# A change to a kernel

A Trainium2 kernel in raw Bass. Each change is traced through the code before it is run; then its result is given, and at the end why.

## The inputs

From the reference program:

~~~python
kernel_name = 'mk_xattn_ffn_d1_seqx_r8_0ba293'
~~~

The reference program's inputs, by name, type and shape:

~~~text
x: float32 [32, 64, 512]
ctx_4096: float32 [32, 64, 512]
L0_xattn_Wq: float32 [64, 64]
L0_xattn_bq: float32 [64]
L0_xattn_Wk: float32 [64, 64]
L0_xattn_bk: float32 [64]
L0_xattn_Wv: float32 [64, 64]
L0_xattn_bv: float32 [64]
L0_xattn_Wo: float32 [64, 64]
L0_xattn_bo: float32 [64]
L0_ffn_gate_w: int32 [512, 1792]
L0_ffn_gate_z: int32 [4, 1792]
L0_ffn_gate_s: float32 [4, 1792]
L0_ffn_up_w: int32 [512, 1792]
L0_ffn_up_z: int32 [4, 1792]
L0_ffn_up_s: float32 [4, 1792]
L0_ffn_down_w: int32 [1792, 512]
L0_ffn_down_z: int32 [14, 512]
L0_ffn_down_s: float32 [14, 512]
~~~

## The kernel

This version passes the check below. Parts that the changes do not touch are left out, as marked.

~~~python
from contextlib import ExitStack
import concourse.bass as bass
from concourse import mybir
F32 = mybir.dt.float32
F32R = mybir.dt.float32r
I32 = mybir.dt.int32
ALU = mybir.AluOpType
ACT = mybir.ActivationFunctionType
AX_X = mybir.AxisListType.X
P = 128
EPS = 1e-5
def xattn_ffn(nc, x, ctx, Wq, bq, Wk, bk, Wv, bv, Wo, bo,
              gate_w, gate_z, gate_s, up_w, up_z, up_s, down_w, down_z, down_s, out):
    B, D, L = x.shape
    Lh = 64
    NC = L // P
    NT = B * D // P
    I = gate_w.shape[1]
    NG = L // P
    NI = I // P
    CT = 4
    NCH = NT // CT
    CR = CT * P
    NS = NCH * NI
    SCALE = 1.0 / Lh ** 0.5
    assert 2 * D == P and L == 512 and CT == NC == NG and NI % 2 == 0 and down_w.shape == (I, L)
    PRE = CT
    def step_at(q):
        n, r = (2 * (q // 8), q % 8) if q % 2 == 0 else (2 * ((q - 3) // 8) + 1, (q - 3) % 8)
        return (n, r // 2) if 0 <= n < NS else None
    def down_at(q):
        return divmod(q - LATE, NC) if 0 <= q - LATE < NC * NS else None
    LATE = 12
    PLACES = 4 * NS + LATE
    PER = 4 * NI
    burst_after = {1: ("SV", PRE)}
    x_after, y_after, ln1_after = {}, {}, {}
    for c in range(NCH - 1):
        q0, t0 = PER * c, CT * (c + 1)
        for i, (kind, j) in enumerate([("QK", 1), ("M", 0), ("SV", 1), ("QK", 2), ("MA", 1), ("SV", 2), ("QK", 3),
                                       ("MA", 2), ("SV", 3), ("QK", 4), ("MA", 3), ("A", 3), ("SV", 4)]):
            if t0 + j < NT:
                burst_after[q0 + 5 + 4 * i] = (kind, t0 + j)
        for j, q in enumerate((32, 44, 51, 55)):
            x_after[q0 + q] = t0 + j
        for j, q in ((1, 0), (2, 10), (3, 23), (4, 35)):
            if t0 + j < NT:
                ln1_after[q0 + q] = t0 + j
    for c in range(1, NCH):
        for i, q in enumerate((19, 20, 24, 31)):
            y_after[PER * c + q] = CT * (c - 1) + i
    qk_after = {q: t for q, (kind, t) in burst_after.items() if kind == "QK"}
    sv_after = {q: t for q, (kind, t) in burst_after.items() if kind == "SV"}
# ... lines 54 to 56 left out
    before = {k: p for p, k in zip([("M", PRE - 1)] + burst_seq, burst_seq)}
# ... lines 58 to 69 left out
    slot = {u: i for i, u in enumerate(ring)}
# ... lines 71 to 75 left out
    pieces.append(("d", 0, NI // 2 - 1))
    piece_at = {p: k for k, p in enumerate(pieces)}
    NP = len(pieces)
    ZR = 2
    EARLY = 6
    piece_after = {q: EARLY + i for i, q in enumerate((7, 10, 12, 15, 19, 21, 24, 27, 31, 33, 36, 38, 43, 44, 47))}
    half_after = {q + 1: k for q, k in piece_after.items()}
    assert len(piece_after) == NP - EARLY
    def by_vector(k):
        return k >= EARLY and k % 2 == 0
    def ready(k):
        v = sum(by_vector(i) for i in range(k + 1))
        return v, k + 1 - v
    with ExitStack() as keep:
        def sem(name):
            return keep.enter_context(nc.semaphore(name))
        def sb(name, shape, dt=F32, stack=keep):
            return stack.enter_context(nc.sbuf_tensor(name, shape, dt))
# ... lines 94 to 97 left out
            wd_in = sb("wd_in", [P, NI, L], I32, s1)
        wgu = sb("wgu", [P, 2, NG, I], F32R)
        wd = sb("wd", [P, NI, L], F32R)
        yT0 = sb("yT0", [P, NC, CR])
        with ExitStack() as s2:
            z_in = sb("z_in", [P, ZR, 2 * CR], I32, s2)
        yT1 = sb("yT1", [P, NC, CR])
        yT = [yT0, yT1]
        with ExitStack() as s3:
            ctx_pre = sb("ctx_pre", [P, PRE, L], F32, s3)
        hr = sb("hr", [P, 2, 2, CR], F32R)
# ... lines 109 to 114 left out
        t_sb = sb("t_sb", [P, 2, CR])
        u_sb = sb("u_sb", [P, CR])
# ... lines 117 to 119 left out
        wraw = xn2[0:D, 0, 0:4 * D].rearrange("o (m i) -> o m i", m=4)
# ... lines 121 to 123 left out
        e_sb = sb("e_sb", [P, 2, NC, D])
        aT = sb("aT", [P, 2, 4 * D])
        ident = sb("ident", [P, P])
        wT = sb("wT", [P, 4, D])
        warm = sb("warm", [P, 1])
        bqk_in = sb("bqk_in", [P, 2, D])
        bqk = sb("bqk", [P, 2, NC, D])
# ... lines 131 to 144 left out
        banks = keep.enter_context(nc.psum_tensor("banks", [P, 8, 512], F32))
        G_BANK, U_BANK, RING_BANK = (0, 2), (1, 3), 4
        s_wsm, s_wsm2, s_bias, s_bx, s_bvo, s_sc, s_id, s_warm = (
            sem(n) for n in ("s_wsm", "s_wsm2", "s_bias", "s_bx", "s_bvo", "s_sc", "s_id", "s_warm"))
        s_x = [sem(f"s_xin{t}") for t in range(NT)]
        s_ctxp = [sem(f"s_ctxp{t}") for t in range(PRE)]
        s_ctx = [sem(f"s_ctx{i}") for i in range(2)]
        s_w = [sem(f"s_w{k}") for k in range(NP)]
        s_zp = [sem(f"s_zp{i}") for i in range(ZR)]
        s_dif, s_deqa, s_deqv = sem("s_dif"), sem("s_deqa"), sem("s_deqv")
        s_tr, s_wT, s_prep, s_scl = sem("s_tr"), sem("s_wT"), sem("s_prep"), sem("s_scl")
        s_st = [sem(f"s_st{m}") for m in range(2)]
# ... lines 157 to 162 left out
        s_qk, s_mx, s_sub, s_exp, s_sum, s_ri, s_p = (
            sem(n) for n in ("s_qk", "s_mx", "s_sub", "s_exp", "s_sum", "s_ri", "s_p"))
        s_v, s_aT, s_x1 = sem("s_v"), sem("s_aT"), sem("s_x1")
        s_full, s_free, s_xhi = sem("s_full"), sem("s_free"), sem("s_xhi")
# ... lines 167 to 170 left out
        s_tanh, s_gt, s_uf, s_h, s_hi, s_lo = (
            sem(n) for n in ("s_tanh", "s_gt", "s_uf", "s_h", "s_hi", "s_lo"))
        s_out = sem("s_out")
        def tiles(a):
            return a.rearrange("b d l -> (b d) l").rearrange("(t p) l -> p t l", p=P)
        xf, cf, of = tiles(x), tiles(ctx), tiles(out)
        def ctx_of(t):
            return ctx_pre[:, t, :] if t < PRE else ctx_sb[:, t % 2, :]
        def wait_ctx(eng, t):
            if t < PRE:
                eng.wait_ge(s_ctxp[t], 16)
            else:
                eng.wait_ge(s_ctx[t % 2], 16 * ((t - PRE) // 2 + 1))
        def pair(kind, t):
            if kind == "QK":
                return 0 if t <= PRE else 6
            return 2 if t < PRE and kind in "SA" else 6
        def blocks(bank):
            return banks[:, bank, :].rearrange("p (c r) -> p c r", c=NC)
        def unit_bank(u):
            return RING_BANK + slot[u] % 2
        def piece_of(gu, d, k):
            where, m, i = pieces[k]
            return gu[:, m, :, 2 * i * P:(2 * i + 2) * P] if where == "gu" else d[:, 2 * i:2 * i + 2, :]
        def piece_z(k):
            zt = z_in[:, k % ZR, :]
            return zt.rearrange("p (g n) -> p g n", g=NG if pieces[k][0] == "gu" else 2)
        def wait_weights(eng, k):
            v, a = ready(k)
            if v:
                eng.wait_ge(s_deqv, 2 * v)
            eng.wait_ge(s_deqa, a)
        def wait_zeros(eng, k):
            eng.wait_ge(s_zp[k % ZR], 16 * (k // ZR + 1))
        def flat(a):
            return a[:, :, :, :].rearrange("p m g t -> p (m g t)")
        block = keep.enter_context(nc.Block())
        @block.sync
        def _(sync):
            def load_x(t):
                sync.dma_start(x_sb[:, t, :], xf[:, t, :]).then_inc(s_x[t], 16)
            def load_ctx(t):
                if t < PRE:
                    sync.dma_start(ctx_pre[:, t, :], cf[:, t, :]).then_inc(s_ctxp[t], 16)
                    return
                if t >= PRE + 2:
                    sync.wait_ge(s_bV, t - 1)
                sync.dma_start(ctx_sb[:, t % 2, :], cf[:, t, :]).then_inc(s_ctx[t % 2], 16)
            def load_w(k):
                where, m, i = pieces[k]
                if where == "gu":
                    w = (gate_w, up_w)[m][:, 2 * i * P:(2 * i + 2) * P]
                else:
                    w = down_w[2 * i * P:(2 * i + 2) * P, :]
                sync.dma_start(piece_of(wgu_in, wd_in, k), w.rearrange("(g p) n -> p g n", p=P)).then_inc(s_w[k], 16)
            def load_zeros(k):
                where, m, i = pieces[k]
                if k >= ZR:
                    wait_weights(sync, k - ZR)
                if where == "gu":
                    z = (gate_z, up_z)[m][:, 2 * i * P:(2 * i + 2) * P]
                else:
                    z = down_z[2 * i:2 * i + 2, :]
                sync.dma_start(piece_z(k), z.partition_broadcast(P)).then_inc(s_zp[k % ZR], 16)
            CTX_AT = {EARLY + 1: PRE + 2, EARLY + 5: PRE + 3, EARLY + 9: PRE + 4, EARLY + 12: PRE + 5}
            load_x(0)
            sync.dma_start(wraw[:, 3, :], Wv).then_inc(s_wsm2, 16)
            load_ctx(0)
            sync.dma_start(wraw[:, 2, :], Wo).then_inc(s_wsm2, 16)
            load_x(1)
            sync.dma_start(s_raw[0:NG * NI, 0, :], gate_s.rearrange("g (t p) -> (g t) p", p=P)).then_inc(s_sc, 16)
            sync.dma_start(s_raw[NG * NI:2 * NG * NI, 0, :],
                           up_s.rearrange("g (t p) -> (g t) p", p=P)).then_inc(s_sc, 16)
            sync.dma_start(s_raw[0:NI * NC, 1, :], down_s.rearrange("g (t p) -> (g t) p", p=P)).then_inc(s_sc, 16)
            load_ctx(1)
            load_x(2)
# ... lines 247 to 263 left out
                if 4 <= k < 4 + NT - PRE - 2:
                    load_x(PRE - 2 + k)
            for c in range(1, NCH):
                for t in (CT * c + 6, CT * c + 7):
                    if t < NT:
                        load_ctx(t)
                for t in range(CT * (c - 1), CT * c):
                    sync.wait_ge(s_free, slot["Y", t] + 1)
                    sync.dma_start(of[:, t, :], x_sb[:, t, :]).then_inc(s_out, 16)
                for t in (CT * c + 8, CT * c + 9):
                    if t < NT:
                        load_ctx(t)
            for b in range(NC):
                sync.wait_ge(s_free, slot["YB", b] + 1)
                cols = slice(b * P, (b + 1) * P)
                sync.dma_start(of[:, NT - CT:, cols], x_sb[:, NT - CT:, cols]).then_inc(s_out, 16)
            sync.wait_ge(s_out, 16 * NT)
        @block.gpsimd
        def _(pool):
            pool.memset(ident[:, :], 0.0).then_inc(s_id, 1)
            pool.wait_ge(s_id, 1)
            pool.affine_select(out=ident[:, :], in_=ident[:, :], compare_op=ALU.not_equal, fill=1.0,
# ... lines 286 to 288 left out
                for m, v in enumerate((bv, bo)):
                    pool.dma_start(bvo[h * D:(h + 1) * D, m:m + 1],
                                   v.rearrange("(o a) -> o a", a=1)).then_inc(s_bvo, 16)
            pool.wait_ge(s_bias, 32)
            pool.tensor_copy(bqk[:, :, :, :], bqk_in[:, :, :].unsqueeze(2).to_broadcast([P, 2, NC, D])).then_inc(s_bx, 1)
            pool.wait_ge(s_id, 3)
            def rstd(m, t):
                pool.wait_ge(s_ve[m], t + 1)
                pool.tensor_tensor(rs[:, m, t:t + 1], ve[:, m, t:t + 1], power[:, :], ALU.pow).then_inc(s_rs[m], 1)
            def weigh(t):
                pool.wait_ge(s_ri, t + 1)
                e = e_sb[:, :, :, :].rearrange("p h c e -> p (h c) e")
                pool.tensor_tensor(e, e, ri[:, :].unsqueeze(2).to_broadcast([P, 2 * NC, D]), ALU.mult).then_inc(s_p, 1)
            def norm1(t):
                pool.wait_ge(s_nm[0], t + 1)
                pool.wait_ge(s_bQK, t - 1)
                pool.tensor_scalar(xn[:, t % 2, :], x_sb[:, t, :], rs[:, 0, t:t + 1], nm[:, 0, t:t + 1],
                                   ALU.mult, ALU.add).then_inc(s_xnp, 1)
            def norm2(t):
                pool.wait_ge(s_nm[1], t + 1)
                pool.wait_ge(s_full, slot["X", t - 2] + 1)
                pool.tensor_scalar(xn2[:, t % 2, :], x_sb[:, t, :], rs[:, 1, t:t + 1], nm[:, 1, t:t + 1],
                                   ALU.mult, ALU.add).then_inc(s_xn2p, 1)
            def less_zeros(k):
                pool.wait_ge(s_w[k], 16)
                wait_zeros(pool, k)
                pool.tensor_tensor(piece_of(wgu_in, wd_in, k), piece_of(wgu_in, wd_in, k), piece_z(k),
                                   ALU.subtract).then_inc(s_dif, 1)
            def product(n):
                h = t_sb[:, n % 2, :]
                pool.wait_ge(s_gt, n + 1)
                pool.wait_ge(s_uf, n + 1)
                pool.tensor_tensor(h, h, u_sb[:, :], ALU.mult).then_inc(s_h, 1)
            def high(n):
                pool.wait_ge(s_h, n + 1)
                if n >= 2:
                    pool.wait_ge(s_full, slot["D", n - 2, NC - 1] + 1)
                else:
                    pool.wait_ge(s_bV, PRE)
                pool.tensor_copy(hr[:, n % 2, 0, :], t_sb[:, n % 2, :]).then_inc(s_hi, 1)
            def low(n):
                pool.wait_ge(s_hi, n + 1)
                pool.tensor_tensor(hr[:, n % 2, 1, :], t_sb[:, n % 2, :], hr[:, n % 2, 0, :].bitcast(F32),
                                   ALU.subtract).then_inc(s_lo, 1)
            rstd(0, 0)
            rstd(0, 1)
            rstd(0, 2)
            for j in range(PRE):
                weigh(j)
                if j >= 1:
                    rstd(1, j - 1)
                if j + 3 <= PRE:
                    rstd(0, j + 3)
                less_zeros(j)
            rstd(1, PRE - 1)
            for k in range(PRE, EARLY):
                less_zeros(k)
            for q in range(PLACES):
                at = step_at(q)
                if at and at[1] == NG - 1:
                    product(at[0])
                    high(at[0])
                    low(at[0])
# ... lines 352 to 364 left out
        def _(act):
            def load(s, dst, src):
                act.dma_start(dst, src).then_inc(s, 16)
            act.wait_ge(s_warm, 1)
            act.activation(warm[:, :], warm[:, :], ACT.Exp)
            load(s_wsm, wraw[:, 0, :], Wq)
            load(s_wsm, wraw[:, 1, :], Wk)
            for m, v in enumerate((bq, bk)):
                load(s_bias, bqk_in[:, m, :], v.rearrange("(a o) -> a o", a=1).partition_broadcast(P))
            def normalise(dst, m, t):
                act.wait_ge(s_nm[m], t + 1)
                return act.activation(dst, x_sb[:, t, :], ACT.Identity, bias=nm[:, m, t:t + 1],
                                      scale=rs[:, m, t:t + 1])
            def norm1(t):
                if t >= 2:
                    act.wait_ge(s_bQK, t - 1)
                normalise(xn[:, t % 2, :], 0, t).then_inc(s_xn, 1)
            def norm2(t):
                if t < 2:
                    act.wait_ge(s_tr, t + 1)
                else:
                    act.wait_ge(s_full, slot["X", t - 2] + 1)
                normalise(xn2[:, t % 2, :], 1, t).then_inc(s_xn2, 1)
            def take_v(t):
                act.wait_ge(s_bV, t + 1)
                if t >= PRE:
                    act.wait_ge(s_bS, t + 1)
                if t >= 2:
                    act.wait_ge(s_bA, t - 1)
                act.activation(v_sb[:, t % 2, :, :], banks[:, 6:8, 256:512], ACT.Identity,
                               bias=bvo[:, 0:1]).then_inc(s_v, 1)
            def power_of(t):
                act.wait_ge(s_sub, t + 1)
                act.activation(e_sb[:, :, :, :], e_sb[:, :, :, :], ACT.Exp, scale=SCALE).then_inc(s_exp, 1)
            def take_a(t):
                act.wait_ge(s_bM, t + 1)
                if t >= 1:
                    act.wait_ge(s_bA, t)
                if t >= PRE:
                    act.wait_ge(s_x1, t)
                act.copy(aT[:, :, :], banks[:, 6:8, 0:256]).then_inc(s_aT, 1)
            def take_x(t):
                act.wait_ge(s_full, slot["X", t] + 1)
                c = t // CT
                if c >= 2:
                    act.wait_ge(s_U[1], 2 * NI * (c - 1))
                cols = slice(t % CT * P, (t % CT + 1) * P)
                act.copy(xT[:, c % 2, 0, :, cols], blocks(unit_bank(("X", t)))).then_inc(s_xhi, 1)
            def convert(k):
                act.wait_ge(s_dif, ready(k)[1])
                act.copy(piece_of(wgu, wd, k), piece_of(wgu_in, wd_in, k)).then_inc(s_deqa, 1)
            def rescale(n, g):
                it = n % NI
                for bank, full, done, m in ((G_BANK[n % 2], s_G, s_Gs, 0), (U_BANK[n % 2], s_U, s_Us, 1)):
                    act.wait_ge(full[n % 2], NG * (n // 2) + g + 1)
                    act.activation(banks[:, bank, :], banks[:, bank, :], ACT.Copy,
                                   scale=ratio[:, m, g, it:it + 1]).then_inc(done[n % 2], 1)
            def gate(n):
                it = n % NI
                act.wait_ge(s_G[n % 2], NG * (n // 2 + 1))
                if n >= 2:
                    act.wait_ge(s_lo, n - 1)
                act.activation(t_sb[:, n % 2, :], banks[:, G_BANK[n % 2], :], ACT.Tanh,
                               scale=half_g[:, it:it + 1]).then_inc(s_tanh, 1)
            def take_u(n):
                it = n % NI
                act.wait_ge(s_U[n % 2], NG * (n // 2 + 1))
                if n >= 1:
                    act.wait_ge(s_h, n)
                act.activation(u_sb[:, :], banks[:, U_BANK[n % 2], :], ACT.Copy,
                               scale=last_u[:, it:it + 1]).then_inc(s_uf, 1)
            norm1(0)
            norm1(1)
            act.wait_ge(s_bvo, 64)
            take_v(0)
            for j in range(PRE):
                power_of(j)
                if j + 2 <= PRE:
                    norm1(j + 2)
                if j >= 2:
                    take_x(j - 2)
                take_a(j)
                if j >= 1:
                    norm2(j - 1)
                if j + 1 < PRE:
                    take_v(j + 1)
                    convert(j)
            take_x(PRE - 2)
            norm2(PRE - 1)
            convert(PRE - 1)
            take_x(PRE - 1)
            for k in range(PRE, EARLY):
                convert(k)
            act.wait_ge(s_prep, 1)
            for q in range(PLACES):
                at = step_at(q)
                if at and at[1] < NG - 1:
                    rescale(*at)
                elif at:
                    gate(at[0])
                    take_u(at[0])
                if q in sv_after:
                    take_v(sv_after[q])
                if q - 3 in sv_after:
                    power_of(sv_after[q - 3])
                if q - 1 in mix_after:
                    take_a(mix_after[q - 1])
                if q in x_after:
                    take_x(x_after[q])
                if q - 2 in piece_after and not by_vector(piece_after[q - 2]):
                    convert(piece_after[q - 2])
        @block.tensor
        def _(pe):
            HALVES = [slice(i * D, (i + 1) * D) for i in range(2)]
            TURNS = [(0, 0), (0, 1), (1, 0), (1, 1)]
            def project(t):
                at = pair("QK", t)
                wait_ctx(pe, t)
                if t <= PRE:
                    pe.wait_ge(s_xn, t + 1)
                else:
                    pe.wait_ge(s_xnp, t - PRE)
                for m, src in enumerate((xn[:, t % 2, :], ctx_of(t))):
                    for c in range(NC):
                        for b, hp in TURNS:
                            r, k = HALVES[b], HALVES[hp]
                            h = 2 * c + hp
                            mm = pe.matmul(banks[k, at + b, (m * NC + c) * D:(m * NC + c + 1) * D],
                                           src[r, h * Lh:(h + 1) * Lh], wT[r, m, :], start=True, stop=True)
                mm.then_inc(s_bQK, 1)
            def score(t):
                at = pair("S", t)
                pe.wait_ge(s_qk, 2 * (t + 1))
                for c in range(NC):
                    for hp, b in TURNS:
                        r, o = HALVES[hp], HALVES[b]
                        mm = pe.matmul(banks[o, at + hp, c * D:(c + 1) * D], qkT[r, b, c * D:(c + 1) * D],
                                       qkT[r, b, (NC + c) * D:(NC + c + 1) * D], start=True, stop=True)
                mm.then_inc(s_bS, 1)
            def values(t):
                wait_ctx(pe, t)
                for b, g in TURNS:
                    r, o = HALVES[b], HALVES[g]
                    mm = pe.matmul(banks[o, 6 + b, 256:512], wT[r, 3, :], ctx_of(t)[r, g * 256:(g + 1) * 256],
                                   start=True, stop=True)
                mm.then_inc(s_bV, 1)
            def mix(t):
                pe.wait_ge(s_p, t + 1)
                for j in range(NC):
                    for b, g in TURNS:
                        r, o = HALVES[b], HALVES[g]
                        h = NC * g + j
                        mm = pe.matmul(banks[o, 6 + b, j * D:(j + 1) * D], e_sb[r, h % 2, h // 2, :], wT[r, 2, :],
                                       start=True, stop=True)
                mm.then_inc(s_bM, 1)
            def apply(t):
                at = pair("A", t)
                pe.wait_ge(s_aT, t + 1)
                pe.wait_ge(s_v, t + 1)
                for j in range(NC):
                    for g, b in TURNS:
                        r, o = HALVES[g], HALVES[b]
                        mm = pe.matmul(banks[o, at + g, 256 + j * Lh:256 + (j + 1) * Lh],
                                       aT[r, b, j * D:(j + 1) * D], v_sb[r, t % 2, b, j * Lh:(j + 1) * Lh],
                                       start=True, stop=True)
                mm.then_inc(s_bA, 1)
            def free_slot(u):
                if slot[u] >= 2:
                    pe.wait_ge(s_free, slot[u] - 1)
                return banks[:, unit_bank(u), :]
            def turn_x(t):
                bank = free_slot(("X", t))
                if t < PRE:
                    pe.wait_ge(s_xn2, t + 1)
                else:
                    pe.wait_ge(s_xn2p, t - PRE + 1)
                for g in range(NG):
                    mm = pe.transpose(bank[:, g * P:(g + 1) * P], xn2[:, t % 2, g * P:(g + 1) * P], ident[:, :])
                mm.then_inc(s_full, 1)
            def turn_y(t):
                c, i = divmod(t, CT)
                bank = free_slot(("Y", t))
                pe.wait_ge(s_free, slot["D", NI * (c + 1) - 1, NC - 1] + 1)
                for b in range(NC):
                    mm = pe.transpose(bank[:, b * P:(b + 1) * P], yT[c % 2][:, b, i * P:(i + 1) * P], ident[:, :])
                mm.then_inc(s_full, 1)
            def turn_last(b):
                bank = free_slot(("YB", b))
                pe.wait_ge(s_free, slot["D", NS - 1, b] + 1)
                for i in range(CT):
                    mm = pe.transpose(bank[:, i * P:(i + 1) * P], yT[(NCH - 1) % 2][:, b, i * P:(i + 1) * P],
                                      ident[:, :])
                mm.then_inc(s_full, 1)
            def gate_up(n, g):
# ... lines 559 to 568 left out
                for bank, full, done, last, m in ((G_BANK[n % 2], s_G, s_Gs, s_gt, 0),
# ... lines 570 to 572 left out
                    elif n >= 2:
                        pe.wait_ge(last, n - 1)
                    w = wgu[:, m, g, it * P:(it + 1) * P]
                    pe.matmul(banks[:, bank, :], w, xT[:, c % 2, 0, g, :], start=g == 0, stop=False,
                              skip_group_check=True)
                    pe.matmul(banks[:, bank, :], w, xT[:, c % 2, 1, g, :], start=False, stop=True,
                              skip_group_check=True).then_inc(full[n % 2], 1)
            def down(n, b):
                it = n % NI
                bank = free_slot(("D", n, b))
                if b == 0:
                    pe.wait_ge(s_lo, n + 1)
                    if n < NI and n % 2 == 0:
                        wait_weights(pe, piece_at["d", 0, it // 2])
                w = wd[:, it, b * P:(b + 1) * P]
                pe.matmul(bank, w, hr[:, n % 2, 0, :], start=True, stop=False)
                pe.matmul(bank, w, hr[:, n % 2, 1, :], start=False, stop=True).then_inc(s_full, 1)
            def wait_burst(kind, t):
                if kind == "QK":
                    pe.wait_ge(s_qk, 2 * (t + 1))
                elif kind == "SV":
                    pe.wait_ge(s_sub, t + 1)
                    pe.wait_ge(s_v, t + 1)
                elif kind == "A":
                    pe.wait_ge(s_x1, t + 1)
                else:
                    pe.wait_ge(s_aT, t + 1)
            pe.wait_ge(s_id, 2)
            pe.wait_ge(s_wsm, 32)
            pe.wait_ge(s_wsm2, 32)
            for m in range(4):
                for r in HALVES:
                    mm = pe.matmul(banks[r, 0, m * D:(m + 1) * D], wraw[:, m, :], ident[0:D, 0:D], start=True, stop=True)
            mm.then_inc(s_tr, 1)
            pe.wait_ge(s_wT, 1)
            project(0)
            ng, nd = 2 * NG * NI, NI * NC
            pe.wait_ge(s_sc, 48)
            pe.transpose(banks[:, 4, 0:ng], s_raw[0:ng, 0, :], ident[0:ng, 0:ng])
            pe.transpose(banks[:, 4, ng:ng + nd], s_raw[0:nd, 1, :], ident[0:nd, 0:nd]).then_inc(s_tr, 1)
            score(0)
            values(0)
            pe.wait_ge(s_qk, 2)
            project(1)
            for j in range(PRE):
# ... lines 618 to 623 left out
                    if j >= 1:
                        pe.wait_ge(s_x1, j)
                    score(j + 1)
                if j + 2 <= PRE:
                    pe.wait_ge(s_qk, 2 * (j + 2))
                    project(j + 2)
                if j >= 2:
                    if j == 2:
                        pe.wait_ge(s_pr, 1)
                        pe.wait_ge(s_scl, 1)
                    turn_x(j - 2)
                pe.wait_ge(s_v, j + 1)
                mix(j)
                if j + 1 < PRE:
                    pe.wait_ge(s_aT, j + 1)
# ... lines 639 to 643 left out
            for q in range(PLACES):
# ... lines 645 to 655 left out
                if q in burst_after:
                    kind, t = burst_after[q]
                    wait_burst(*before[kind, t])
                    if kind == "QK":
                        project(t)
# ... lines 661 to 671 left out
        def _(dve):
            def stats(m, t):
                if m == 0:
                    dve.wait_ge(s_x[t], 16)
                else:
                    dve.wait_ge(s_x1, t + 1)
                dve.bn_stats(st6[:, m, :], x_sb[:, t, :]).then_inc(s_st[m], 1)
                dve.wait_ge(s_st[m], t + 1)
                dve.bn_aggr(mv[:, m, t, :], st6[:, m, :]).then_inc(s_ag[m], 1)
                dve.wait_ge(s_ag[m], t + 1)
                dve.tensor_scalar(ve[:, m, t:t + 1], mv[:, m, t, 1:2], EPS, None, ALU.add).then_inc(s_ve[m], 1)
            def shift(m, t):
                dve.wait_ge(s_rs[m], t + 1)
                dve.tensor_scalar(nm[:, m, t:t + 1], mv[:, m, t, 0:1], rs[:, m, t:t + 1], -1.0,
                                  ALU.mult, ALU.mult).then_inc(s_nm[m], 1)
            def take_qk(t, b):
                at = pair("QK", t)
                dve.wait_ge(s_bQK, t + 1)
                if t >= 1:
                    dve.wait_ge(s_bS, t)
                dve.tensor_tensor(qkT[:, b, :], banks[:, at + b, :],
                                  bqk[:, :, :, :].rearrange("p m c o -> p (m c o)"), ALU.add).then_inc(s_qk, 1)
            def scores(t):
                at = pair("S", t)
                return banks[:, at:at + 2, 0:256].rearrange("p h (c e) -> p h c e", e=D)
            def heads(a):
                return a[:, :].rearrange("p (h c) -> p h c", h=2)
            def most(t):
                dve.wait_ge(s_bS, t + 1)
                if t >= PRE:
                    dve.wait_ge(s_v, t + 1)
                dve.tensor_reduce(heads(mx), scores(t), AX_X, ALU.max).then_inc(s_mx, 1)
            def less_max(t):
                dve.wait_ge(s_mx, t + 1)
                if t >= 1:
                    dve.wait_ge(s_bM, t)
                dve.tensor_tensor(e_sb[:, :, :, :], scores(t), heads(mx).unsqueeze(3).to_broadcast([P, 2, NC, D]),
                                  ALU.subtract).then_inc(s_sub, 1)
            def invert(t):
                dve.wait_ge(s_exp, t + 1)
                dve.tensor_reduce(sm[:, :].rearrange("p (h c) -> p h c", h=2), e_sb[:, :, :, :],
                                  AX_X, ALU.add).then_inc(s_sum, 1)
                dve.wait_ge(s_sum, t + 1)
                dve.reciprocal(ri[:, :], sm[:, :]).then_inc(s_ri, 1)
            def residual(t):
                at = pair("A", t)
                dve.wait_ge(s_bA, t + 1)
                if t >= PRE and t % CT < CT - 1:
                    dve.wait_ge(s_bM, t + 2)
                x = x_sb[:, t, :].rearrange("p (g l) -> p g l", g=2)
                dve.scalar_tensor_tensor(x, banks[:, at:at + 2, 256:512], bvo[:, 1:2], x,
                                         ALU.add, ALU.add).then_inc(s_x1, 1)
            def rest_x(t):
                dve.wait_ge(s_xhi, t + 1)
                c = t // CT
                cols = slice(t % CT * P, (t % CT + 1) * P)
                dve.tensor_tensor(xT[:, c % 2, 1, :, cols], blocks(unit_bank(("X", t))),
                                  xT[:, c % 2, 0, :, cols].bitcast(F32), ALU.subtract).then_inc(s_free, 1)
            def less_zeros(k, half):
                dve.wait_ge(s_w[k], 16)
                wait_zeros(dve, k)
                n = (NG if pieces[k][0] == "gu" else 2) // 2
                g = slice(half * n, (half + 1) * n)
                dve.tensor_tensor(piece_of(wgu, wd, k)[:, g, :], piece_of(wgu_in, wd_in, k)[:, g, :],
                                  piece_z(k)[:, g, :], ALU.subtract).then_inc(s_deqv, 1)
            def prepare():
                dve.wait_ge(s_tr, 2)
                ng, nd = 2 * NG * NI, NI * NC
                dve.tensor_copy(sg[:, :, :, :].rearrange("p m g t -> p (m g t)"), banks[:, 4, 0:ng]).then_inc(s_pr, 1)
                dve.tensor_copy(sd[:, :, :].rearrange("p g c -> p (g c)"), banks[:, 4, ng:ng + nd]).then_inc(s_scl, 1)
                dve.wait_ge(s_pr, 1)
                dve.scalar_tensor_tensor(flat(ab), flat(sg), -1.0, flat(sg), ALU.mult, ALU.max).then_inc(s_pr, 1)
                dve.wait_ge(s_pr, 2)
                dve.tensor_reduce(fl[:, :, :], ab[:, :, :, :].rearrange("p m g t -> p m t g"),
                                  AX_X, ALU.max).then_inc(s_pr, 1)
                dve.wait_ge(s_pr, 3)
                dve.tensor_scalar(fl[:, :, :], fl[:, :, :], 2.0 ** -30, 1e-37, ALU.mult, ALU.max).then_inc(s_pr, 1)
                dve.wait_ge(s_pr, 4)
                low = fl[:, :, :].unsqueeze(2).to_broadcast([P, 2, NG, NI])
                dve.tensor_tensor(big[:, :, :, :], ab[:, :, :, :], low, ALU.is_ge).then_inc(s_pr, 1)
                dve.tensor_copy(sp_[:, :, :, :], low).then_inc(s_pr, 1)
                dve.wait_ge(s_pr, 6)
                dve.copy_predicated(flat(sp_), flat(big), flat(sg)).then_inc(s_pr, 1)
            def divide():
                dve.wait_ge(s_pr, 7)
                dve.reciprocal(flat(ab), flat(sp_)).then_inc(s_pr, 1)
                dve.wait_ge(s_pr, 8)
                dve.tensor_tensor(ratio[:, :, :, :], sp_[:, :, 0:NG - 1, :], ab[:, :, 1:NG, :], ALU.mult).then_inc(s_pr, 1)
                dve.tensor_scalar(half_g[:, :], sp_[:, 0, NG - 1, :], 0.5, None, ALU.mult).then_inc(s_pr, 1)
                dve.wait_ge(s_pr, 10)
                dve.tensor_tensor(last_u[:, :], half_g[:, :], sp_[:, 1, NG - 1, :], ALU.mult).then_inc(s_prep, 1)
            def gated(n):
                t = t_sb[:, n % 2, :]
                dve.wait_ge(s_tanh, n + 1)
                dve.scalar_tensor_tensor(t, t, 1.0, banks[:, G_BANK[n % 2], :], ALU.add, ALU.mult).then_inc(s_gt, 1)
            def take_down(n, b):
                c, it = divmod(n, NI)
                u = ("D", n, b)
                y = yT[c % 2][:, b, :]
                bank = banks[:, unit_bank(u), :]
                dve.wait_ge(s_full, slot[u] + 1)
                if it == 0:
                    if c == 1 and b == 0:
                        wait_weights(dve, NP - 1)
                    dve.tensor_scalar(y, bank, sd[:, it, b:b + 1], None, ALU.mult).then_inc(s_free, 1)
                    return
                dve.wait_ge(s_free, slot["D", n - 1, b] + 1)
                dve.scalar_tensor_tensor(y, bank, sd[:, it, b:b + 1], y, ALU.mult, ALU.add).then_inc(s_free, 1)
            def add_y(t):
                dve.wait_ge(s_full, slot["Y", t] + 1)
                dve.tensor_tensor(x_sb[:, t, :], banks[:, unit_bank(("Y", t)), :], x_sb[:, t, :],
                                  ALU.add).then_inc(s_free, 1)
            def add_last(b):
                dve.wait_ge(s_full, slot["YB", b] + 1)
                y = x_sb[:, NT - CT:, b * P:(b + 1) * P]
                dve.tensor_tensor(y, blocks(unit_bank(("YB", b))), y, ALU.add).then_inc(s_free, 1)
            dve.memset(warm[:, :], 0.0).then_inc(s_warm, 1)
            stats(0, 0)
            shift(0, 0)
            dve.wait_ge(s_tr, 1)
            dve.tensor_copy(wT[:, :, :].rearrange("p m o -> p (m o)"), banks[:, 0, 0:4 * D]).then_inc(s_wT, 1)
            stats(0, 1)
            shift(0, 1)
            dve.wait_ge(s_bx, 1)
            take_qk(0, 0)
            take_qk(0, 1)
# ... lines 798 to 828 left out
            for q in range(PLACES):
                at = step_at(q)
                if at and at[1] == NG - 1:
                    gated(at[0])
                if down_at(q):
                    n, b = down_at(q)
                    take_down(n, b)
                    if n == NS - 1 and b >= 1:
# ... lines 837 to 866 left out
_INS = ["x", "ctx_4096", "L0_xattn_Wq", "L0_xattn_bq", "L0_xattn_Wk", "L0_xattn_bk", "L0_xattn_Wv", "L0_xattn_bv",
        "L0_xattn_Wo", "L0_xattn_bo", "L0_ffn_gate_w", "L0_ffn_gate_z", "L0_ffn_gate_s", "L0_ffn_up_w",
        "L0_ffn_up_z", "L0_ffn_up_s", "L0_ffn_down_w", "L0_ffn_down_z", "L0_ffn_down_s"]
def kernel(**inputs):
# ... lines 871 to 875 left out
    for name in _INS:
        a = np.ascontiguousarray(inputs[name])
        arrays[f"in_{name}"] = a
        args.append(nc.dram_tensor(f"in_{name}", a.shape, mybir.dt.from_np(a.dtype), kind="ExternalInput").ap())
    out = nc.dram_tensor("out", arrays["in_x"].shape, F32, kind="ExternalOutput").ap()
# ... lines 881 to 883 left out
~~~

## The check

Each version is built for the chip and then run in the instruction-level simulator with its race detector on. The run must end, and the outputs must be finite and agree with the reference within bounds. A version can fail by a data race, a semaphore race, a deadlock, NaN or inf, wrong values, a read of memory that it has not written, or a refusal by the build. The simulator fills memory that was never written with NaN and refuses most reads of bytes that still belong to an earlier tile.

## Change 1, to the kernel above

~~~diff
--- before.py
+++ after.py
@@ -30,24 +30,25 @@
         return (n, r // 2) if 0 <= n < NS else None
     def down_at(q):
         return divmod(q - LATE, NC) if 0 <= q - LATE < NC * NS else None
-    LATE = 12
+    LATE = 11
     PLACES = 4 * NS + LATE
     PER = 4 * NI
     burst_after = {1: ("SV", PRE)}
     x_after, y_after, ln1_after = {}, {}, {}
     for c in range(NCH - 1):
-        q0, t0 = PER * c, CT * (c + 1)
-        for i, (kind, j) in enumerate([("QK", 1), ("M", 0), ("SV", 1), ("QK", 2), ("MA", 1), ("SV", 2), ("QK", 3),
-                                       ("MA", 2), ("SV", 3), ("QK", 4), ("MA", 3), ("A", 3), ("SV", 4)]):
+        q0, t0 = PER * c + (4 if c == 0 else 0), CT * (c + 1)
+        for q, kind, j in ((1, "QK", 1), (5, "M", 0), (8, "SV", 1), (12, "QK", 2), (16, "MA", 1), (19, "SV", 2),
+                           (23, "QK", 3), (27, "MA", 2), (30, "SV", 3), (34, "QK", 4), (38, "MA", 3), (41, "A", 3),
+                           (45, "SV", 4)):
             if t0 + j < NT:
-                burst_after[q0 + 5 + 4 * i] = (kind, t0 + j)
-        for j, q in enumerate((32, 44, 51, 55)):
+                burst_after[q0 + q] = (kind, t0 + j)
+        for j, q in enumerate((22, 33, 44, 48)):
             x_after[q0 + q] = t0 + j
-        for j, q in ((1, 0), (2, 10), (3, 23), (4, 35)):
+        for j, q in ((1, -4), (2, 6), (3, 14), (4, 29)):
             if t0 + j < NT:
                 ln1_after[q0 + q] = t0 + j
     for c in range(1, NCH):
-        for i, q in enumerate((19, 20, 24, 31)):
+        for i, q in enumerate((15, 18, 26, 37)):
             y_after[PER * c + q] = CT * (c - 1) + i
     qk_after = {q: t for q, (kind, t) in burst_after.items() if kind == "QK"}
     sv_after = {q: t for q, (kind, t) in burst_after.items() if kind == "SV"}
@@ -76,13 +77,17 @@
     pieces.append(("d", 0, NI // 2 - 1))
     piece_at = {p: k for k, p in enumerate(pieces)}
     NP = len(pieces)
-    ZR = 2
-    EARLY = 6
-    piece_after = {q: EARLY + i for i, q in enumerate((7, 10, 12, 15, 19, 21, 24, 27, 31, 33, 36, 38, 43, 44, 47))}
+    EARLY = 4
+    piece_after = {q: EARLY + i for i, q in enumerate((0, 2, 4, 9, 11, 14, 19, 21, 25, 27, 32, 33, 37, 38, 43, 44, 47))}
     half_after = {q + 1: k for q, k in piece_after.items()}
     assert len(piece_after) == NP - EARLY
     def by_vector(k):
-        return k >= EARLY and k % 2 == 0
+        return k >= 8 and k % 2 == 0
+    def zeros_at(k):
+        return k % 4 if k < 8 else 2 + k % 2
+    zeros_so_far = [sum(zeros_at(i) == zeros_at(k) for i in range(k + 1)) for k in range(NP)]
+    def zeros_last(k):
+        return max((i for i in range(k) if zeros_at(i) == zeros_at(k)), default=None)
     def ready(k):
         v = sum(by_vector(i) for i in range(k + 1))
         return v, k + 1 - v
@@ -98,9 +103,9 @@
             wd_in = sb("wd_in", [P, NI, L], I32, s1)
         wgu = sb("wgu", [P, 2, NG, I], F32R)
         wd = sb("wd", [P, NI, L], F32R)
+        with ExitStack() as s2:
+            z_in = sb("z_in", [P, 4, 2 * CR], I32, s2)
         yT0 = sb("yT0", [P, NC, CR])
-        with ExitStack() as s2:
-            z_in = sb("z_in", [P, ZR, 2 * CR], I32, s2)
         yT1 = sb("yT1", [P, NC, CR])
         yT = [yT0, yT1]
         with ExitStack() as s3:
@@ -150,7 +155,7 @@
         s_ctxp = [sem(f"s_ctxp{t}") for t in range(PRE)]
         s_ctx = [sem(f"s_ctx{i}") for i in range(2)]
         s_w = [sem(f"s_w{k}") for k in range(NP)]
-        s_zp = [sem(f"s_zp{i}") for i in range(ZR)]
+        s_zp = [sem(f"s_zp{i}") for i in range(4)]
         s_dif, s_deqa, s_deqv = sem("s_dif"), sem("s_deqa"), sem("s_deqv")
         s_tr, s_wT, s_prep, s_scl = sem("s_tr"), sem("s_wT"), sem("s_prep"), sem("s_scl")
         s_st = [sem(f"s_st{m}") for m in range(2)]
@@ -193,7 +198,7 @@
             where, m, i = pieces[k]
             return gu[:, m, :, 2 * i * P:(2 * i + 2) * P] if where == "gu" else d[:, 2 * i:2 * i + 2, :]
         def piece_z(k):
-            zt = z_in[:, k % ZR, :]
+            zt = z_in[:, zeros_at(k), :]
             return zt.rearrange("p (g n) -> p g n", g=NG if pieces[k][0] == "gu" else 2)
         def wait_weights(eng, k):
             v, a = ready(k)
@@ -201,7 +206,7 @@
                 eng.wait_ge(s_deqv, 2 * v)
             eng.wait_ge(s_deqa, a)
         def wait_zeros(eng, k):
-            eng.wait_ge(s_zp[k % ZR], 16 * (k // ZR + 1))
+            eng.wait_ge(s_zp[zeros_at(k)], 16 * zeros_so_far[k])
         def flat(a):
             return a[:, :, :, :].rearrange("p m g t -> p (m g t)")
         block = keep.enter_context(nc.Block())
@@ -225,18 +230,22 @@
                 sync.dma_start(piece_of(wgu_in, wd_in, k), w.rearrange("(g p) n -> p g n", p=P)).then_inc(s_w[k], 16)
             def load_zeros(k):
                 where, m, i = pieces[k]
-                if k >= ZR:
-                    wait_weights(sync, k - ZR)
+                last = zeros_last(k)
+                if last is not None and by_vector(last):
+                    sync.wait_ge(s_deqv, 2 * ready(last)[0])
+                elif last is not None:
+                    sync.wait_ge(s_dif, ready(last)[1])
                 if where == "gu":
                     z = (gate_z, up_z)[m][:, 2 * i * P:(2 * i + 2) * P]
                 else:
                     z = down_z[2 * i:2 * i + 2, :]
-                sync.dma_start(piece_z(k), z.partition_broadcast(P)).then_inc(s_zp[k % ZR], 16)
-            CTX_AT = {EARLY + 1: PRE + 2, EARLY + 5: PRE + 3, EARLY + 9: PRE + 4, EARLY + 12: PRE + 5}
+                sync.dma_start(piece_z(k), z.partition_broadcast(P)).then_inc(s_zp[zeros_at(k)], 16)
+            CTX_AT = {9: PRE + 2, 11: PRE + 3, 15: PRE + 4, 18: PRE + 5}
             load_x(0)
-            sync.dma_start(wraw[:, 3, :], Wv).then_inc(s_wsm2, 16)
             load_ctx(0)
-            sync.dma_start(wraw[:, 2, :], Wo).then_inc(s_wsm2, 16)
+            for m, v in enumerate((bq, bk)):
+                sync.dma_start(bqk_in[:, m, :],
+                               v.rearrange("(a o) -> a o", a=1).partition_broadcast(P)).then_inc(s_bias, 16)
             load_x(1)
             sync.dma_start(s_raw[0:NG * NI, 0, :], gate_s.rearrange("g (t p) -> (g t) p", p=P)).then_inc(s_sc, 16)
             sync.dma_start(s_raw[NG * NI:2 * NG * NI, 0, :],
@@ -264,15 +273,11 @@
                 if 4 <= k < 4 + NT - PRE - 2:
                     load_x(PRE - 2 + k)
             for c in range(1, NCH):
-                for t in (CT * c + 6, CT * c + 7):
-                    if t < NT:
-                        load_ctx(t)
+                for t in range(CT * c + 6, min(CT * c + 10, NT)):
+                    load_ctx(t)
                 for t in range(CT * (c - 1), CT * c):
                     sync.wait_ge(s_free, slot["Y", t] + 1)
                     sync.dma_start(of[:, t, :], x_sb[:, t, :]).then_inc(s_out, 16)
-                for t in (CT * c + 8, CT * c + 9):
-                    if t < NT:
-                        load_ctx(t)
             for b in range(NC):
                 sync.wait_ge(s_free, slot["YB", b] + 1)
                 cols = slice(b * P, (b + 1) * P)
@@ -289,8 +294,6 @@
                 for m, v in enumerate((bv, bo)):
                     pool.dma_start(bvo[h * D:(h + 1) * D, m:m + 1],
                                    v.rearrange("(o a) -> o a", a=1)).then_inc(s_bvo, 16)
-            pool.wait_ge(s_bias, 32)
-            pool.tensor_copy(bqk[:, :, :, :], bqk_in[:, :, :].unsqueeze(2).to_broadcast([P, 2, NC, D])).then_inc(s_bx, 1)
             pool.wait_ge(s_id, 3)
             def rstd(m, t):
                 pool.wait_ge(s_ve[m], t + 1)
@@ -332,6 +335,8 @@
                                    ALU.subtract).then_inc(s_lo, 1)
             rstd(0, 0)
             rstd(0, 1)
+            pool.wait_ge(s_bias, 32)
+            pool.tensor_copy(bqk[:, :, :, :], bqk_in[:, :, :].unsqueeze(2).to_broadcast([P, 2, NC, D])).then_inc(s_bx, 1)
             rstd(0, 2)
             for j in range(PRE):
                 weigh(j)
@@ -339,13 +344,13 @@
                     rstd(1, j - 1)
                 if j + 3 <= PRE:
                     rstd(0, j + 3)
-                less_zeros(j)
+                if j < PRE - 1:
+                    less_zeros(j)
             rstd(1, PRE - 1)
-            for k in range(PRE, EARLY):
-                less_zeros(k)
+            less_zeros(PRE - 1)
             for q in range(PLACES):
                 at = step_at(q)
-                if at and at[1] == NG - 1:
+                if at and at[1] == NG - 1 and at[0] < NS - 1:
                     product(at[0])
                     high(at[0])
                     low(at[0])
@@ -369,8 +374,8 @@
             act.activation(warm[:, :], warm[:, :], ACT.Exp)
             load(s_wsm, wraw[:, 0, :], Wq)
             load(s_wsm, wraw[:, 1, :], Wk)
-            for m, v in enumerate((bq, bk)):
-                load(s_bias, bqk_in[:, m, :], v.rearrange("(a o) -> a o", a=1).partition_broadcast(P))
+            load(s_wsm2, wraw[:, 2, :], Wv)
+            load(s_wsm2, wraw[:, 3, :], Wo)
             def normalise(dst, m, t):
                 act.wait_ge(s_nm[m], t + 1)
                 return act.activation(dst, x_sb[:, t, :], ACT.Identity, bias=nm[:, m, t:t + 1],
@@ -381,7 +386,7 @@
                 normalise(xn[:, t % 2, :], 0, t).then_inc(s_xn, 1)
             def norm2(t):
                 if t < 2:
-                    act.wait_ge(s_tr, t + 1)
+                    act.wait_ge(s_tr, t + 2)
                 else:
                     act.wait_ge(s_full, slot["X", t - 2] + 1)
                 normalise(xn2[:, t % 2, :], 1, t).then_inc(s_xn2, 1)
@@ -433,6 +438,10 @@
                     act.wait_ge(s_h, n)
                 act.activation(u_sb[:, :], banks[:, U_BANK[n % 2], :], ACT.Copy,
                                scale=last_u[:, it:it + 1]).then_inc(s_uf, 1)
+            def high(n):
+                act.wait_ge(s_h, n + 1)
+                act.wait_ge(s_full, slot["D", n - 2, NC - 1] + 1)
+                act.copy(hr[:, n % 2, 0, :], t_sb[:, n % 2, :]).then_inc(s_hi, 1)
             norm1(0)
             norm1(1)
             act.wait_ge(s_bvo, 64)
@@ -443,18 +452,17 @@
                     norm1(j + 2)
                 if j >= 2:
                     take_x(j - 2)
+                if j >= 1:
+                    convert(j - 1)
                 take_a(j)
                 if j >= 1:
                     norm2(j - 1)
                 if j + 1 < PRE:
                     take_v(j + 1)
-                    convert(j)
             take_x(PRE - 2)
             norm2(PRE - 1)
+            take_x(PRE - 1)
             convert(PRE - 1)
-            take_x(PRE - 1)
-            for k in range(PRE, EARLY):
-                convert(k)
             act.wait_ge(s_prep, 1)
             for q in range(PLACES):
                 at = step_at(q)
@@ -463,6 +471,8 @@
                 elif at:
                     gate(at[0])
                     take_u(at[0])
+                    if at[0] == NS - 1:
+                        high(at[0])
                 if q in sv_after:
                     take_v(sv_after[q])
                 if q - 3 in sv_after:
@@ -471,8 +481,8 @@
                     take_a(mix_after[q - 1])
                 if q in x_after:
                     take_x(x_after[q])
-                if q - 2 in piece_after and not by_vector(piece_after[q - 2]):
-                    convert(piece_after[q - 2])
+                if q - 4 in piece_after and not by_vector(piece_after[q - 4]):
+                    convert(piece_after[q - 4])
         @block.tensor
         def _(pe):
             HALVES = [slice(i * D, (i + 1) * D) for i in range(2)]
@@ -505,7 +515,7 @@
                 wait_ctx(pe, t)
                 for b, g in TURNS:
                     r, o = HALVES[b], HALVES[g]
-                    mm = pe.matmul(banks[o, 6 + b, 256:512], wT[r, 3, :], ctx_of(t)[r, g * 256:(g + 1) * 256],
+                    mm = pe.matmul(banks[o, 6 + b, 256:512], wT[r, 2, :], ctx_of(t)[r, g * 256:(g + 1) * 256],
                                    start=True, stop=True)
                 mm.then_inc(s_bV, 1)
             def mix(t):
@@ -514,7 +524,7 @@
                     for b, g in TURNS:
                         r, o = HALVES[b], HALVES[g]
                         h = NC * g + j
-                        mm = pe.matmul(banks[o, 6 + b, j * D:(j + 1) * D], e_sb[r, h % 2, h // 2, :], wT[r, 2, :],
+                        mm = pe.matmul(banks[o, 6 + b, j * D:(j + 1) * D], e_sb[r, h % 2, h // 2, :], wT[r, 3, :],
                                        start=True, stop=True)
                 mm.then_inc(s_bM, 1)
             def apply(t):
@@ -599,17 +609,22 @@
                     pe.wait_ge(s_aT, t + 1)
             pe.wait_ge(s_id, 2)
             pe.wait_ge(s_wsm, 32)
+            for m in range(2):
+                for r in HALVES:
+                    mm = pe.matmul(banks[r, 4, m * D:(m + 1) * D], wraw[:, m, :], ident[0:D, 0:D], start=True, stop=True)
+            mm.then_inc(s_tr, 1)
             pe.wait_ge(s_wsm2, 32)
-            for m in range(4):
+            for m in range(2, 4):
                 for r in HALVES:
-                    mm = pe.matmul(banks[r, 0, m * D:(m + 1) * D], wraw[:, m, :], ident[0:D, 0:D], start=True, stop=True)
+                    mm = pe.matmul(banks[r, 5, m * D:(m + 1) * D], wraw[:, m, :], ident[0:D, 0:D], start=True, stop=True)
             mm.then_inc(s_tr, 1)
             pe.wait_ge(s_wT, 1)
             project(0)
+            pe.wait_ge(s_sc, 48)
             ng, nd = 2 * NG * NI, NI * NC
-            pe.wait_ge(s_sc, 48)
             pe.transpose(banks[:, 4, 0:ng], s_raw[0:ng, 0, :], ident[0:ng, 0:ng])
             pe.transpose(banks[:, 4, ng:ng + nd], s_raw[0:nd, 1, :], ident[0:nd, 0:nd]).then_inc(s_tr, 1)
+            pe.wait_ge(s_wT, 2)
             score(0)
             values(0)
             pe.wait_ge(s_qk, 2)
@@ -624,14 +639,14 @@
                     if j >= 1:
                         pe.wait_ge(s_x1, j)
                     score(j + 1)
-                if j + 2 <= PRE:
-                    pe.wait_ge(s_qk, 2 * (j + 2))
-                    project(j + 2)
                 if j >= 2:
                     if j == 2:
                         pe.wait_ge(s_pr, 1)
                         pe.wait_ge(s_scl, 1)
                     turn_x(j - 2)
+                if j + 2 <= PRE:
+                    pe.wait_ge(s_qk, 2 * (j + 2))
+                    project(j + 2)
                 pe.wait_ge(s_v, j + 1)
                 mix(j)
                 if j + 1 < PRE:
@@ -735,7 +750,7 @@
                 dve.tensor_tensor(piece_of(wgu, wd, k)[:, g, :], piece_of(wgu_in, wd_in, k)[:, g, :],
                                   piece_z(k)[:, g, :], ALU.subtract).then_inc(s_deqv, 1)
             def prepare():
-                dve.wait_ge(s_tr, 2)
+                dve.wait_ge(s_tr, 3)
                 ng, nd = 2 * NG * NI, NI * NC
                 dve.tensor_copy(sg[:, :, :, :].rearrange("p m g t -> p (m g t)"), banks[:, 4, 0:ng]).then_inc(s_pr, 1)
                 dve.tensor_copy(sd[:, :, :].rearrange("p g c -> p (g c)"), banks[:, 4, ng:ng + nd]).then_inc(s_scl, 1)
@@ -764,6 +779,16 @@
                 t = t_sb[:, n % 2, :]
                 dve.wait_ge(s_tanh, n + 1)
                 dve.scalar_tensor_tensor(t, t, 1.0, banks[:, G_BANK[n % 2], :], ALU.add, ALU.mult).then_inc(s_gt, 1)
+            def product(n):
+                h = t_sb[:, n % 2, :]
+                dve.wait_ge(s_lo, n)
+                dve.wait_ge(s_gt, n + 1)
+                dve.wait_ge(s_uf, n + 1)
+                dve.tensor_tensor(h, h, u_sb[:, :], ALU.mult).then_inc(s_h, 1)
+            def low(n):
+                dve.wait_ge(s_hi, n + 1)
+                dve.tensor_tensor(hr[:, n % 2, 1, :], t_sb[:, n % 2, :], hr[:, n % 2, 0, :].bitcast(F32),
+                                  ALU.subtract).then_inc(s_lo, 1)
             def take_down(n, b):
                 c, it = divmod(n, NI)
                 u = ("D", n, b)
@@ -771,8 +796,8 @@
                 bank = banks[:, unit_bank(u), :]
                 dve.wait_ge(s_full, slot[u] + 1)
                 if it == 0:
-                    if c == 1 and b == 0:
-                        wait_weights(dve, NP - 1)
+                    if c <= 1 and b == 0:
+                        wait_weights(dve, NP - 1 if c else 5)
                     dve.tensor_scalar(y, bank, sd[:, it, b:b + 1], None, ALU.mult).then_inc(s_free, 1)
                     return
                 dve.wait_ge(s_free, slot["D", n - 1, b] + 1)
@@ -788,8 +813,11 @@
             dve.memset(warm[:, :], 0.0).then_inc(s_warm, 1)
             stats(0, 0)
             shift(0, 0)
-            dve.wait_ge(s_tr, 1)
-            dve.tensor_copy(wT[:, :, :].rearrange("p m o -> p (m o)"), banks[:, 0, 0:4 * D]).then_inc(s_wT, 1)
+            for i in range(2):
+                dve.wait_ge(s_tr, i + 1)
+                m = slice(2 * i, 2 * i + 2)
+                dve.tensor_copy(wT[:, m, :], banks[:, 4 + i, 2 * i * D:(2 * i + 2) * D].rearrange(
+                    "p (m o) -> p m o", m=2)).then_inc(s_wT, 1)
             stats(0, 1)
             shift(0, 1)
             dve.wait_ge(s_bx, 1)
@@ -830,6 +858,9 @@
                 at = step_at(q)
                 if at and at[1] == NG - 1:
                     gated(at[0])
+                    if at[0] == NS - 1:
+                        product(at[0])
+                        low(at[0])
                 if down_at(q):
                     n, b = down_at(q)
                     take_down(n, b)
~~~

### Trace

**1. The diff by hunk.**
- Schedule constants: `LATE` 12 to 11; `burst_after`, `x_after`, `ln1_after` and `y_after` get new places.
- `ZR` goes; `EARLY` 6 to 4; new `piece_after`; `by_vector` starts at 8; new `zeros_at`, `zeros_so_far`, `zeros_last`.
- `z_in` becomes [P,4,2*CR] and moves before `yT0`; `s_zp` has four semaphores.
- `load_zeros` waits on `s_dif` or `s_deqv`; `CTX_AT` is re-keyed.
- Wv and Wo move to the act queue (`wraw` 2 and 3); bias loads move to sync; output and context loads are reordered.
- Pool: the `bqk` copy moves; last `product`/`high`/`low` leave for DVE, act and DVE.
- Act: `convert` places; `norm2` waits `s_tr` t+2.
- PE: weight turns use banks 4 and 5 in two groups; `values`/`mix` swap wT indices; `turn_x` precedes `project`.
- DVE: `prepare` waits 3; two wT copies; `take_down` waits for piece 5 when c=0.

**2. Sizes.** `NP - EARLY` was 15 with EARLY 6, so NP=21. The new list has 17 entries and 21-4=17, so the assert holds. Three pieces per two steps give NI=14 and PER=56.

**3. z_in over yT0 and yT1.** A slot is 2*512*4 = 4096 bytes, so four are 16384. yT0 and yT1 are 4*512*4 = 8192 each. Once s2 closes, yT0 covers slots 0 and 1, and yT1 covers 2 and 3. The old layout used 8192+8192, so `ctx_pre` stays put and the total does not grow.
Can yT0 be written while zeros are still used? `zeros_at` gives slots 0 and 1 only to k=0,1,4,5. `take_down(0,0)` runs `wait_weights(dve, NP - 1 if c else 5)`: ready(5)=(0,6), so s_deqa>=6. `convert(5)` waits s_dif 6, after pool's read of slot 1. For yT1, c=1 waits for piece 20. Both are covered; b=1..3 follow on DVE after the waited instruction.

**4. Slot reuse.** k=4: last=0, s_dif>=1. k=8: slot 2, last=6, s_dif>=7. k=10: last=8 is by vector, s_deqv>=2, two halves. k=11: last=9, ready(9)=(1,9), s_dif>=9; pool pieces through 9 are 0..7 and 9, nine in all. The counts for `s_zp` follow: slot 2 sees k=2,6,8,10 as 16,32,48,64. The consumer waits s_zp before it increments, so two loads on one semaphore are never both in flight. Waiting on s_dif alone is enough, since only pool reads z for these pieces.

**5. First weights.** Act loads Wv to `wraw[:, 2, :]` and Wo to 3; `values` reads wT 2 and `mix` reads wT 3, so names agree. Each semaphore has two loads and a wait of 32. PE writes bank 4 columns 0:128 and bank 5 columns 128:256; DVE's copy reads `2*i*D:(2*i+2)*D`, 0:128 and 128:256.
Is bank 4 rewritten during the copy? The scale transposes follow `pe.wait_ge(s_wT, 1)`. PE may write bank 5 while DVE reads bank 4; the Trainium skill's PSUM page makes a collision a matter of one bank and quadrant, so these differ. `pe.wait_ge(s_wT, 2)` precedes `score(0)` and `values(0)`, and also every later ring use of bank 5. Bank 4's ring use is behind s_pr and s_scl.
`wraw` lies in `xn2` slot 0: `norm2(0)` waits s_tr 2, all weight turns. `norm2(1)` waits 3, the scale turns, should `s_raw` (definition left out) share slot 1. `prepare` waits 3 likewise.

**6. Prologue order.** `turn_x(0)` at j=2 waits s_xn2 1 from act's j=1: `convert(0)` there needs pool's j=0 `less_zeros(0)`, `take_a(1)` needs PE's `mix(1)` at j=1. Neither needs `project(4)`. `convert(3)` follows pool's `less_zeros(3)`. The `bqk` copy comes after `rstd(0,1)`, and DVE asks for s_bx only after `shift(0,1)`. No cycle among the printed lines; DVE's loop is partly left out.

**7. Pieces in the loop.** The order of `pieces` is left out; a two-gu, then one-down order fits its length and last entry but is not shown. On it, 5 and 6 convert at 6 and 8 for step 4 at q=16; 8 is done at 12 and 9 at 18 for q=24; 19 converts at 48 for the down at 51; 20 is done at 48 for 59. These meet their uses. Does sync stall? `load_ctx(7)` at k=11 waits s_bV 6, SV 5 at q=12, while piece 11 is used about q=21. `load_ctx(8)` at k=15 waits SV 6 at q=23, piece 15 at 33. `load_ctx(9)` waits SV 7 at 34, piece 18 at 43. Context 6 at k=9 needs s_dif 7, pool's q=4, ahead of QK 6 at 16.

**8. Burst places.** c=0 gives QK5 5, M4 9, SV5 12, QK6 16, MA5 20, SV6 23, up to SV8 49; c=1 begins at 57, so keys do not collide. Gaps of 3 follow only M and MA, where PE waits s_aT, and act takes it at q+1. `take_a` also waits s_x1 from DVE's `residual`, whose place is left out. Normalisation distances: ln1 to QK is 5, 6, 9, 5 against 5, 7, 6, 6 before; MA or A to X is at least 6, as before.
X at 26 meets act's `power_of(6)` at 23+3 first. That needs DVE's `less_max` before its `rest_x`; the place is left out, though QK at +4 needs s_sub as well. This stays the open risk.

**9. Ring with LATE=11.** PLACES=4*NS+11 includes the last down at 4*NS+10. D(0,0) is at 11, after step 0 ends at 6. Y places: D(14c-1,3) is at 56c+10 and the first Y at 56c+15. X and Y places never coincide. Lines building the ring are left out.

**10. Last step on three engines.** n=NS-1 ends at q=4n+5. Act's `high` waits D(n-2,3), which PE issues at 4n+6, one place later. Is there a cycle, as DVE sits in `low` before its take_down of D(n-2,2)? `free_slot` for slot s waits s_free>=s-1, so only D(n-2,1) must be freed. That was at DVE's 4n+4. No X, Y or burst lies there: place 57 of the last chunk, Y ends at 37. PE reaches it, act copies, DVE goes on.
Semaphores: `dve.wait_ge(s_lo, n)` makes all pool increments of s_h, s_hi and s_lo precede the new engine's ones. `take_u` precedes `high`. The `t_sb` and `hr` operands are SBUF, legal on act and DVE; PE waits s_lo n+1, behind s_hi.

**11. Output order.** `load_ctx(12)` waits SV10 at 75 and 13 waits SV11 at 86, now before the stores; nothing that PE runs depends on those stores. Contexts 14 and 15 follow Y 3 at 93 and are used after 112.

**12. Weighing.** No fault follows from the printed lines. The riskiest new access is yT0 over the zero slots, closed by the wait for piece 5; the last step's wait across a place is closed by `free_slot`'s two-slot allowance. The residual risk is a deadlock from places in left-out DVE lines. The forecast is a pass.

Verdict before the run: it passes the check (chance of passing: 81 in 100).

### Result

The version passed the check. It also gave the right result on a Trainium2 chip.

## Why change 1 passed

A near version failed with a semaphore race:

~~~text
SemaphoreRace: Activation (I-2112) increments semaphore 207:s_hi from 55 to 56 and is not ordered after Pool (I-852)'s wait for it >= 55, which can be met by Pool (I-850) (incremented it to 55) and also by this update: on hardware the wait may pass after either.
~~~

From that version to this one:

~~~diff
--- before.py
+++ after.py
@@ -782,4 +782,5 @@
             def product(n):
                 h = t_sb[:, n % 2, :]
+                dve.wait_ge(s_lo, n)
                 dve.wait_ge(s_gt, n + 1)
                 dve.wait_ge(s_uf, n + 1)
~~~

The most exposed place is the last step, where `product`, `high` and `low` leave Pool (`at[0] < NS - 1`) for DVE, Activation and DVE. The message's "from 55 to 56" gives NS=56, so the step is n=55.

Pool's `low(54)` waits `s_hi` >= 55, meant for its own `high(54)`. Without the added line, Activation's `high(55)` needs `s_h` >= 56 from DVE's `product(55)`, and that needs `s_gt` and `s_uf`. `take_u(55)` waits `s_h` >= 55, so those prove only that Pool's `product(54)` is done. D(53,3) proves only `s_lo` 54. Nothing puts Activation's increment after Pool's wait. That is the near version's message: Pool's I-850 or Activation's I-2112 can meet it.

`dve.wait_ge(s_lo, n)` waits for 55, which only the completion of Pool's `low(54)` supplies. That instruction stands behind the `s_hi` wait on Pool. The chain `s_lo` 55, `product(55)`, `s_h` 56, `high(55)` then orders the increment after it.

The rule comes from the message: a wait that a later, unordered increment can also meet is a race. In the kernel before the change Pool alone incremented `s_hi`. An early pass would let `low(54)` start without waiting for the completion of `high(54)`; what it would then read was not run.

The trace in hindsight. Step 10 decided it: it quoted `dve.wait_ge(s_lo, n)` and said it puts Pool's increments of `s_h`, `s_hi` and `s_lo` before those of the new engines. That is the line the near version lacks. Step 12 ranked yT0 over the zero slots as riskiest and left this line out, though the near run shows what it prevents.



With NS=56, step 10's places recount: the last gate is at 225, D(53,3) at 226, and D(53,1) is freed at 224, so `high(55)` can proceed.

Steps 7, 8 and 9 rested partly on left-out lines (the order of `pieces`, the DVE places, the ring). The pass settles their doubts for the simulator, and the chip run agrees.

To carry over. When one iteration's semaphore increments move from one engine to another, check that the first of the new increments cannot also meet the old engine's last wait on that semaphore; ordering it after that wait, as here, ensures this.
